# A change to a kernel

A Trainium2 kernel in raw Bass. Each change is traced through the code before it is run; then its result is given, and at the end why.

## The kernel

This version passes the check below. Parts that the changes do not touch are left out, as marked.

~~~python
from contextlib import ExitStack
import concourse.bass as bass
from concourse import mybir
F32 = mybir.dt.float32
ALU = mybir.AluOpType
ACT = mybir.ActivationFunctionType
AX = mybir.AxisListType
P = 128
N = 256
NB = N // P
LAST = N - 2
C0 = 16
# ... lines 13 to 25 stand in the diff
SLOTS2 = 8
LEVELS = 4
NEAR = 1e-12
DEFLATE = 0.45 * 8 * 2.0 ** -24 / 2 ** 0.5
def gnn_spectral_kernel(nc, x, adj, g_w1, g_w2, g_w3, s_w1, s_b1, s_w2, s_b2, out):
# ... lines 31 to 40 left out
    with ExitStack() as ctx:
        def sb(name, shape):
            return ctx.enter_context(nc.sbuf_tensor(name, shape, F32))
# ... lines 44 to 50 left out
        cut = sb("cut", [P, KS])
        cut0 = sb("cut0", [P, C0])
        points0 = sb("points0", [P, C0])
        cnt0 = sb("cnt0", [P, C0])
        found0 = sb("found0", [P, NB, 4])
        index = sb("index", [P, NB])
# ... lines 57 to 60 left out
        v2 = sb("v2", [P, F])
        c1 = sb("c1", [P, 1])
        c2 = sb("c2", [P, F])
        mhalf = sb("mhalf", [P, NB])
# ... lines 65 to 71 stand in the diff
        A = sb("A", [P, NB, N])
        tmp = sb("tmp", [P, NB, N])
        QT = sb("QT", [P, NB, N])
        V = sb("V", [P, NB, N])
# ... lines 76 to 91 left out
        root_s = sb("root_s", [P, 2])
        sc = sb("sc", [P, 12])
        Eb = sb("Eb", [P, N])
        Db = sb("Db", [P, N])
# ... lines 96 to 105 stand in the diff
        lo = sb("lo", [P, NB])
        step = sb("step", [P, 1])
        lam = sb("lam", [P, NB])
        ext = sb("ext", [P, 8])
# ... lines 110 to 120 stand in the diff
        early = sb("early", [P, 2 * N])
# ... lines 122 to 132 stand in the diff
        lev = sb("lev", [P, 6, NB, 16])
        sgn = sb("sgn", [P, 4, NB])
        thr = sb("thr", [P, 2])
        T = sb("T", [P, NB, N])
# ... lines 137 to 181 left out
        diag_ready, diag_rows, tri_v, sturm_v, vec_v = sem("diag_ready"), sem("diag_rows"), sem("tri_v"), sem("sturm_v"), sem("vec_v")
# ... lines 183 to 188 left out
        w_ready, ln2_p, bias_rows = sem("w_ready"), sem("ln2_p"), sem("bias_rows")
        unit, evac, x1_ready, x1_saved = sem("unit"), sem("evac"), sem("x1_ready"), sem("x1_saved")
        ln2_v, h2_ready = sem("ln2_v"), sem("h2_ready")
        turned, turned_saved, projected, proj_saved = (
# ... lines 193 to 199 stand in the diff
        def blocks(k0):
# ... lines 201 to 215 stand in the diff
        NU = len(UNITS)
        AT = {n: i for i, n in enumerate(UNITS)}
        SIZE = {"agg": 4, "hid": 4, "agg2": 4, "hid2": 8, "g3": 16, "res": 4}
        PARTS = {"agg": 1, "hid": 1, "agg2": 1, "hid2": 2, "g3": 4, "res": 1}
# ... lines 220 to 234 stand in the diff
            return [i for i, m in slot if m == (2 if UNITS[i][0] == "hid" else SIZE[UNITS[i][0]]) - 1]
        @block.sync
        def _(sp):
            sp.dma_start(adj_sb[:, :, :], adj.rearrange("(b p) n -> p b n", p=P)).then_inc(load_adj, 16)
# ... lines 239 to 242 left out
            sp.dma_start(c2[:, :], s_b2.rearrange("(o n) -> o n", o=1).to_broadcast([P, F])).then_inc(load_w, 16)
            def load(dst, sems, pair):
                for j in range(2):
                    sp.dma_start(dst[:, j, :, :], xrows[bass.ds(2 * pair + j, 1), :, :, :]
                                 .rearrange("o p b f -> p (o b) f")).then_inc(sems[j], 16)
            def save_pair(pair):
                sp.wait_ge(x1_ready, 2 * pair + 3)
                for j in range(2):
                    sp.dma_start(x1rows[bass.ds(2 * pair + j, 1), :, :, :].rearrange("o p b f -> p (o b) f"),
# ... lines 252 to 257 left out
            with sp.Fori(0, PAIRS - 2) as t:
# ... lines 259 to 264 left out
            def load_one(b, slot):
                sp.dma_start(xin[:, slot, :, :], x1rows[bass.ds(b, 1), :, :, :]
                             .rearrange("o p b f -> p (o b) f")).then_inc(load_x1[slot], 16)
            def store_one(b, slot):
                sp.wait_ge(fin_ready, b + 2)
                sp.dma_start(outrows[bass.ds(b, 1), :, :, :].rearrange("o p b f -> p (o b) f"),
# ... lines 271 to 275 left out
            with sp.Fori(0, B // SLOTS2 - 1) as t:
# ... lines 277 to 282 left out
        def _(pool):
# ... lines 284 to 289 left out
            for i, value in enumerate((-1.0 / F, 1.0 / F, LN_EPS, -1.0)):
                pool.memset(coef[:, i, :], value).then_inc(consts, 1)
            for i, first in enumerate(FROM_ONE):
                pool.memset(primer[:, i:i + 1], 0.0).then_inc(first, 1)
            pool.wait_ge(consts, 10)
            pool.affine_select(out=ident[:, :, :], in_=ident[:, :, :], compare_op=ALU.not_equal, fill=1.0, base=0,
                               pattern=[[P, NB], [-1, N]], channel_multiplier=1).then_inc(consts, 1)
            pool.affine_select(out=below[:, :, :], in_=below[:, :, :], compare_op=ALU.is_gt, fill=0.0, base=0,
                               pattern=[[P, NB], [-1, N]], channel_multiplier=1).then_inc(consts, 1)
            pool.iota(cut[:, :], pattern=[[1, KS]], base=1, channel_multiplier=0,
                      allow_small_or_imprecise_dtypes=True).then_inc(consts, 1)
            pool.iota(cut0[:, :], pattern=[[1, C0]], base=1, channel_multiplier=C0,
                      allow_small_or_imprecise_dtypes=True).then_inc(consts, 1)
            pool.iota(index[:, :], pattern=[[P, NB]], base=0, channel_multiplier=1,
                      allow_small_or_imprecise_dtypes=True).then_inc(consts, 1)
            pool.wait_ge(consts, CONSTS)
            def keep_reflector(k, b0):
                pool.wait_ge(v_ready, k + 1)
                pool.tensor_copy(Eb[:, bass.ds(k, 1)], sc[:, 4:5])
                pool.tensor_copy(V[:, b0:NB, bass.ds(k, 1)].squeeze(2), v[:, b0:NB]).then_inc(v_saved, 1)
# ... lines 310 to 326 left out
                pool.wait_ge(load_xr[j], 16 * pair + 16)
                pool.wait_ge(evac, NU * pair + AT["res", j, 0] + 2)
                pool.tensor_tensor(xres[:, j, :, :], xres[:, j, :, :], res[:, j, :, :], ALU.add).then_inc(x1_ready, 1)
# ... lines 330 to 336 stand in the diff
                        if s in LN_AT:
                            ln_minus_mean(t + 1, LN_AT.index(s))
                        if s - 2 in LN_AT:
                            ln_scale(t + 1, LN_AT.index(s - 2))
# ... lines 341 to 346 left out
            for l in range(TREE):
# ... lines 348 to 350 left out
                pool.affine_select(out=first_halves, in_=whole, compare_op=ALU.is_ge, fill=0.0, base=-half,
# ... lines 352 to 354 left out
                pool.affine_select(out=first_halves, in_=first_halves, compare_op=ALU.is_ge, fill=0.0,
                                   base=2 * half - 1, pattern=[[2 * half, P // (2 * half)], [0, half]],
# ... lines 357 to 359 left out
            for l in range(TREE):
                pool.tensor_tensor(crossed[:, l, :, :], gramV[:, :, :],
                                   halves[:, l, :].unsqueeze(1).to_broadcast([P, 2, P]), ALU.mult).then_inc(crossed_s, 1)
            with pool.Fori(WITH_STEPS, PAIRS - 1) as t:
# ... lines 364 to 380 left out
            with pool.Fori(0, PAIRS) as t:
# ... lines 382 to 384 left out
        def _(act):
# ... lines 386 to 418 left out
                    act.wait_ge(x1_ready, 2 * pair + j + 1)
                act.activation(dst.rearrange("p a n -> p (a n)"), ring[i % 4][:, :],
                               ACT.Relu if stage in ("hid", "hid2") else ACT.Copy).then_inc(evac, 1)
# ... lines 422 to 429 stand in the diff
                        step_root(k, columns(k0))
                        for i in completed(work_beside[s - 1][1]) if s else []:
                            evacuate(t, i)
                        for j, at in enumerate(LN_AT):
                            if 0 <= s - at < 6 and (s - at) % 2 == 0:
                                LN[(s - at) // 2](t + 1, j)
                        for i in completed(work_beside[s][0]):
                            evacuate(t, i)
                    for i in completed(work_beside[-1][1]):
# ... lines 439 to 463 left out
            def pair_body(pair, more, joins=False):
                for f, (i, part, parts) in enumerate(FRAGS):
# ... lines 466 to 473 left out
            with act.Fori(WITH_STEPS, FIRST_ROUND) as t:
                pair_body(t, True)
            pair_body(FIRST_ROUND, True, True)
            with act.Fori(FIRST_ROUND + 1, PAIRS - 2) as t:
# ... lines 478 to 507 left out
            with act.Fori(0, B // SLOTS2 - 1) as t:
# ... lines 509 to 513 left out
        def _(dve):
            count = [0]
            def link(ins):
                count[0] += 1
                ins.then_inc(setup_v, 1)
                dve.wait_ge(setup_v, count[0])
# ... lines 520 to 528 left out
            link(dve.tensor_reduce(small[:, 0, :], A[:, :, :], AX.X, ALU.add))
            link(dve.tensor_tensor(tmp[:, :, :], adjT[:, :, :], adj_sb[:, :, :], ALU.add))
            link(dve.tensor_reduce(small[:, 1, :], tmp[:, :, :], AX.X, ALU.add))
            link(dve.tensor_tensor(small[:, 1, :], small[:, 1, :], small[:, 0, :], ALU.subtract))
            dve.tensor_scalar(small[:, 2, :], small[:, 1, :], 1e-30, None, ALU.max).then_inc(deg_ready, 1)
            dve.wait_ge(deg_root, 1)
            link(dve.reciprocal(small[:, 4, :], small[:, 3, :]))
# ... lines 536 to 552 left out
            def householder(k, k0, bl):
                b0, c0 = bl[0], columns(k0)
                def done(i):
                    dve.wait_ge(house_v, HOUSE * k + i + 1)
                def at(ins):
                    ins.then_inc(house_v, 1)
                half, inv_len, h_, beta, inv_h, head, scaled, uq, turn_w = (sc[:, i:i + 1] for i in range(1, 10))
                square, length = root_s[:, 0:1], root_s[:, 1:2]
                here = bass.ds(k + 1, 1)
                alpha = xr[:, here]
                done(0)
                dve.wait_ge(xrow, k + 1)
                at(dve.tensor_copy(xr[:, c0:N], p_x[:, c0:N]))
                done(1)
# ... lines 567 to 569 left out
                at(ins)
                at(dve.tensor_scalar(half, alpha, 0.0, 0.5, ALU.is_ge, ALU.subtract))
                dve.wait_ge(root, k + 1)
                at(dve.reciprocal(inv_len, length))
                done(3)
                at(dve.tensor_tensor(scaled, length, half, ALU.mult))
                at(dve.tensor_tensor(uq, square, half, ALU.mult))
                done(6)
                dve.wait_ge(v_saved, k + 1)
                at(dve.scalar_tensor_tensor(beta, inv_len, uq, scaled, ALU.mult, ALU.add))
                done(7)
                dve.scalar_tensor_tensor(qcol[:, b0:NB], A[:, b0:NB, here].squeeze(2), beta, pc[:, b0:NB],
                                         ALU.mult, ALU.add).then_inc(q_ready, 1)
                dve.scalar_tensor_tensor(v[:, b0:NB], ident[:, b0:NB, here].squeeze(2), beta, xc[:, b0:NB],
                                         ALU.mult, ALU.add).then_inc(v_ready, 1)
                at(dve.tensor_scalar(h_, alpha, beta, beta, ALU.add, ALU.mult))
                at(dve.tensor_scalar(head, alpha, beta, None, ALU.add))
                at(dve.tensor_scalar(alpha, alpha, beta, None, ALU.add))
                done(8)
                at(dve.reciprocal(inv_h, h_))
                done(11)
                dve.wait_ge(v_ready, k + 1)
                at(dve.tensor_scalar(vn[:, b0:NB], v[:, b0:NB], inv_h, -1.0, ALU.mult, ALU.mult))
                dve.wait_ge(q_ready, k + 1)
                at(dve.tensor_scalar(qn[:, b0:NB], qcol[:, b0:NB], inv_h, -1.0, ALU.mult, ALU.mult))
                dve.wait_ge(qrow, k + 1)
                at(dve.scalar_tensor_tensor(prods[:, NB - 1, c0:N], p_q[:, c0:N], 1.0, xr[:, c0:N],
                                            ALU.mult, ALU.mult, accum_out=uq))
                done(13)
                at(dve.scalar_tensor_tensor(col[:, b0:NB], vn[:, b0:NB], p_q[:, here],
                                            A[:, b0:NB, here].squeeze(2), ALU.mult, ALU.add))
                done(14)
                at(dve.tensor_scalar(turn_w, uq, inv_h, inv_h, ALU.mult, ALU.mult))
                done(16)
                at(dve.scalar_tensor_tensor(w[:, b0:NB], v[:, b0:NB], turn_w, qn[:, b0:NB], ALU.mult, ALU.add))
                done(17)
                at(dve.scalar_tensor_tensor(col[:, b0:NB], w[:, b0:NB], head, col[:, b0:NB], ALU.mult, ALU.add))
                done(18)
                dve.tensor_tensor(xc[:, b0:NB], col[:, b0:NB], below[:, b0:NB, here].squeeze(2),
# ... lines 609 to 612 left out
                at(ins)
                done(19)
                for b in bl:
                    ins = dve.scalar_tensor_tensor(A[:, b, c0:N], xr[:, c0:N], w[:, b:b + 1], A[:, b, c0:N],
                                                   ALU.mult, ALU.add)
# ... lines 618 to 624 stand in the diff
            for k in TAIL:
                householder(k, k, range(NB - 1, NB))
            dve.wait_ge(house_v, HOUSE * LAST + 1)
            dve.tensor_tensor(tmp[:, :, :], A[:, :, :], ident[:, :, :], ALU.mult).then_inc(diag_ready, 1)
            dve.wait_ge(diag_rows, 1)
            link(dve.tensor_copy(Db[:, :], p_q[:, 0:N]))
# ... lines 631 to 633 left out
            link(dve.tensor_tensor(ne2[:, :], Eb[:, :], Eb[:, :], ALU.mult))
            link(dve.tensor_scalar(ne2[:, :], ne2[:, :], 1e-30, -1.0, ALU.max, ALU.mult))
# ... lines 636 to 639 left out
            link(dve.tensor_tensor(tmp[:, 0, :], Db[:, :], pad[:, :], ALU.subtract))
            link(dve.tensor_tensor(tmp[:, 1, :], Db[:, :], pad[:, :], ALU.add))
            link(dve.tensor_reduce(ext[:, 0:1], tmp[:, 0, :], AX.X, ALU.min))
            link(dve.tensor_reduce(ext[:, 1:2], tmp[:, 1, :], AX.X, ALU.max))
            link(dve.tensor_tensor(ext[:, 2:3], ext[:, 1:2], ext[:, 0:1], ALU.subtract))
            link(dve.tensor_scalar(ext[:, 3:4], ext[:, 2:3], 5e-4, 1e-6, ALU.mult, ALU.add))
            link(dve.tensor_tensor(ext[:, 4:5], ext[:, 0:1], ext[:, 3:4], ALU.subtract))
# ... lines 647 to 693 stand in the diff
                link(dve.scalar_tensor_tensor(dgs[:, :], gramV[:, a, :], 1.0, ident[:, 0, 0:P], ALU.mult, ALU.mult,
                                              accum_out=dg[:, a:a + 1]))
            link(dve.tensor_scalar(dg[:, 0:2], dg[:, 0:2], 0.5, 1e-36, ALU.mult, ALU.max))
            link(dve.reciprocal(dg[:, 2:4], dg[:, 0:2]))
# ... lines 698 to 702 left out
            for q in range(4):
                for a in range(NB):
                    ins = dve.tensor_scalar(flat(tmp), ps[q][:, :], index[:, a:a + 1], None, ALU.is_le, ALU.add,
                                            accum_out=found0[:, a, q:q + 1])
                    link(ins)
# ... lines 708 to 735 stand in the diff
            dve.wait_ge(t_saved, JOINS)
            lam_all = lam[:, :].unsqueeze(1).to_broadcast([P, N, NB])
# ... lines 738 to 769 stand in the diff
            link(dve.tensor_reduce(gmin[:, :], gam[:, :, :].rearrange("p i a -> p a i"), AX.X, ALU.min))
            for b in range(NB):
                link(dve.tensor_scalar(hot[:, b, :], gam[:, :, b], gmin[:, b:b + 1], None, ALU.is_equal))
            link(dve.tensor_scalar(pad[:, :], Eb[:, :], -1.0, None, ALU.mult))
            link(dve.memset(mul_up[:, :, :], 0.0))
            link(dve.memset(mul_dn[:, :, :], 0.0))
            for b in range(NB):
                link(dve.tensor_tensor(mul_up[:, b, 0:N - 1], Rfb[:, 0:N - 1, b], pad[:, 0:N - 1], ALU.mult))
                link(dve.tensor_tensor(mul_dn[:, b, 1:N], Rfb[:, 0:N - 1, NB + b][:, ::-1], pad[:, 0:N - 1], ALU.mult))
            for b in range(NB):
                link(dve.tensor_tensor_scan(up[:, b, ::-1], mul_up[:, b, ::-1], hot[:, b, ::-1], 0.0, ALU.mult, ALU.add))
                link(dve.tensor_tensor_scan(dn[:, b, :], mul_dn[:, b, :], hot[:, b, :], 0.0, ALU.mult, ALU.add))
            link(dve.tensor_tensor(Z[:, :, :], up[:, :, :], dn[:, :, :], ALU.add))
            link(dve.tensor_tensor(Z[:, :, :], Z[:, :, :], hot[:, :, :], ALU.subtract))
            link(dve.tensor_tensor(Zsq[:, :, :], Z[:, :, :], Z[:, :, :], ALU.mult))
            dve.tensor_reduce(nrm[:, 0, :], Zsq[:, :, :], AX.X, ALU.add).then_inc(z_root_in, 1)
            dve.wait_ge(z_root, 1)
            link(dve.reciprocal(nrm[:, 2, :], nrm[:, 1, :]))
# ... lines 788 to 790 left out
            for b in range(NB):
                link(dve.tensor_tensor(T[:, b, :], ident[:, b, :], Db[:, :], ALU.mult))
# ... lines 793 to 798 left out
            for b in range(NB):
                link(dve.tensor_scalar(delta[:, b, :], lamrow[:, :], lam[:, b:b + 1], None, ALU.subtract))
            link(dve.tensor_tensor(tmp[:, :, :], delta[:, :, :], delta[:, :, :], ALU.mult))
            link(dve.tensor_scalar(tmp[:, :, :], tmp[:, :, :], NEAR, None, ALU.add))
            link(dve.reciprocal(winv[:, :, :], tmp[:, :, :]))
# ... lines 804 to 807 left out
            for n in range(REFINE):
                dve.wait_ge(gram, 2 * n + 1)
                link(dve.tensor_copy(flat(up), ps[2][:, :]))
                dve.tensor_tensor(flat(R), flat(ident), ps[1][:, :], ALU.subtract).then_inc(tz_ready, 1)
# ... lines 812 to 825 left out
            for level in range(LEVELS, -1, -1):
                nodes = 2 ** level
                size = N // nodes
                mass = lev[:, 0, :, 0:nodes]
                link(dve.tensor_reduce(mass, Zsq[:, :, :].rearrange("p a (m s) -> p a m s", s=size), AX.X, ALU.add))
                link(dve.tensor_reduce(sgn[:, 0, :], mass, AX.X, ALU.max))
                link(dve.tensor_tensor(mass, mass, sgn[:, 0, :].unsqueeze(2).to_broadcast([P, NB, nodes]),
                                       ALU.is_equal))
                t1, t2 = lev[:, 1, :, 0:nodes], lev[:, 2, :, 0:nodes]
                if level == LEVELS:
                    link(dve.tensor_tensor(t1, Z[:, :, 0:N:size], mass, ALU.mult))
                    link(dve.tensor_reduce(sgn[:, 1, :], t1, AX.X, ALU.add))
# ... lines 838 to 840 left out
                m = size // 2
                link(dve.tensor_tensor(t1, Z[:, :, m - 1:N:size], Eabs[:, m - 1:N:size].unsqueeze(1)
                                       .to_broadcast([P, NB, nodes]), ALU.mult))
                link(dve.tensor_tensor(t2, Z[:, :, m:N:size], Eb[:, m - 1:N:size].unsqueeze(1)
                                       .to_broadcast([P, NB, nodes]), ALU.mult))
                link(dve.tensor_tensor(t1, t1, t2, ALU.add))
                link(dve.tensor_tensor(t1, t1, mass, ALU.mult))
                link(dve.tensor_reduce(sgn[:, 1, :], t1, AX.X, ALU.add))
                link(dve.tensor_scalar(sgn[:, 2, :], sgn[:, 1, :], 0.0, 2.0, ALU.is_lt, ALU.mult))
# ... lines 850 to 852 left out
                link(dve.tensor_tensor(sgn[:, 2, :], sgn[:, 2, :], sgn[:, 3, :], ALU.subtract))
# ... lines 854 to 867 left out
            link(dve.tensor_reduce(usum[:, :], U[:, :, :], AX.X, ALU.add))
            for b in range(NB):
                link(dve.tensor_scalar(shift[:, b, :], c2[:, :], usum[:, b:b + 1], None, ALU.mult))
            def statistics(j, slot, turn):
                dve.wait_ge(load_x1[slot], 16 * turn + 16)
# ... lines 873 to 881 left out
            def save_spec(pair, j):
                dve.wait_ge(spectral, 2 * pair + j + 1)
                dve.tensor_tensor(spec[:, j, :, :],
                                  p2[j][1][:, NB * HS:2 * NB * HS].rearrange("p (a d) -> p a d", a=NB),
                                  floor.unsqueeze(1).to_broadcast([P, NB, HS]), ALU.max).then_inc(spec_saved, 1)
# ... lines 887 to 893 left out
            def body(pair, q, more, turn):
# ... lines 895 to 898 left out
                if more:
                    after = (q + 2) % (SLOTS2 // 2)
                    dve.wait_ge(ln2_v, 4 * NB * (pair + 2))
                    for j in range(2):
                        statistics(j, 2 * after + j, turn + (q + 2) // (SLOTS2 // 2))
# ... lines 904 to 923 left out
            with dve.Fori(0, B // SLOTS2 - 1) as t:
# ... lines 925 to 929 left out
        def _(pe):
# ... lines 931 to 937 left out
            def row(dst, col, bl):
                for b in bl:
                    ins = pe.transpose(dst[:, P * b:P * b + P], col(b).to_broadcast([P, P]), ident[:, 0, 0:P])
# ... lines 941 to 943 left out
            def group(dst, terms):
                return [(dst, a, b, n == 0, n == len(terms) - 1) for n, (a, b) in enumerate(terms)]
            def unit_matmuls(i):
# ... lines 947 to 949 left out
                if stage == "agg":
                    return sum([group(half[f], [(h[:, j, b, P * f:P * f + P], weightT[:, b, :]) for b in range(NB)])
# ... lines 952 to 954 left out
                if stage == "agg2":
                    return sum([group(half[c], [(hid[:, j, b, P * (2 * q + c):P * (2 * q + c) + P], weightT[:, b, :])
                                                for b in range(NB)]) for c in range(2)], [])
                if stage == "hid2":
                    return sum([group(half[c], [(w2[:, d, P * (2 * q + c):P * (2 * q + c) + P], agg2T[:, j, d, :])
                                                for d in range(H1B)]) for c in range(2)], [])
                if stage == "g3":
                    return sum([group(half[m], [(hid2T[:, j, d, P * m:P * m + P], w3[:, d, :]) for d in range(H2B)])
                                for m in range(NB)], [])
                return sum([group(half[m], [(weightT[:, b, P * m:P * m + P], g3[:, j, b, :]) for b in range(NB)])
                            for m in range(NB)], [])
            BEFORE = {"hid": "agg", "agg2": "hid", "hid2": "agg2", "g3": "hid2", "res": "g3"}
            def unit_waits(pair, i):
                stage, j, _ = UNITS[i]
# ... lines 969 to 971 left out
                else:
                    need = max(n for n, (st, jj, _) in enumerate(UNITS) if st == BEFORE[stage] and jj == j)
                    pe.wait_ge(evac, NU * pair + max(need, i - 4) + 2)
            def work(pair, i, first, last):
                if first == 0:
                    unit_waits(pair, i)
                mms = unit_matmuls(i)
                for dst, a, b, start, stop in mms[first:last]:
                    ins = pe.matmul(dst, a, b, start=start, stop=stop)
                if last == len(mms):
# ... lines 982 to 988 left out
                row(p_x, lambda b: xc[:, b:b + 1], bl).then_inc(xrow, 1)
            def step_q(k, bl):
                pe.wait_ge(q_ready, k + 1)
# ... lines 992 to 1000 stand in the diff
                        step_x(k, bl)
                        for i, m in work_beside[s][0]:
                            work(t, i, m, m + 1)
                        step_q(k, bl)
                        for i, m in work_beside[s][1]:
# ... lines 1006 to 1012 left out
            pe.matmul(p_x[:, 5:6], A[:, NB - 1, N - 2:N - 1].to_broadcast([P, P]), ident[:, NB - 1, N - 1:N],
# ... lines 1014 to 1019 left out
            for n, (b, a) in enumerate(((0, 0), (1, 0), (1, 1))):
                ins = pe.transpose(ps[2][:, P * n:P * n + P], V[:, b, P * a:P * a + P], ident[:, 0, 0:P])
            ins.then_inc(gram_v, 1)
            with pe.Fori(WITH_STEPS, FIRST_ROUND) as t:
# ... lines 1024 to 1026 left out
            for c in range(C0):
                ins = pe.transpose(ps[c // 4][:, P * (c % 4):P * (c % 4) + P], cnt0[:, c:c + 1].to_broadcast([P, P]),
# ... lines 1029 to 1051 left out
            def first_rows(_):
                pe.wait_ge(t_saved, 2 * TREE)
                pe.matmul(ps[0][:, 0:N], Tt[:, 0, 0, :], VT[:, 0:2, :].rearrange("p a n -> p (a n)"), start=True, stop=True).then_inc(t_made, 1)
            def first_applied(_):
# ... lines 1056 to 1060 left out
            def second_rows(_):
                pe.wait_ge(t_saved, 2 * TREE + 2)
                pe.matmul(ps[0][:, 0:N], V[:, 1, P:2 * P], QT[:, 1, :], start=True, stop=True).then_inc(t_made, 1)
            def second_solved(_):
                pe.wait_ge(t_saved, 2 * TREE + 3)
                pe.matmul(ps[0][:, N:2 * N], Tt[:, 0, 1, :], M2[:, :], start=True, stop=True).then_inc(t_made, 1)
            def second_applied(_):
# ... lines 1068 to 1072 left out
            for f in range(len(FRAGS)):
# ... lines 1074 to 1076 left out
                fragment(FIRST_ROUND, f)
            with pe.Fori(FIRST_ROUND + 1, PAIRS - 2) as t:
# ... lines 1079 to 1100 left out
            def ztz(n):
                pe.wait_ge(tz_ready, n + 1)
                product(ps[0], Zt, up).then_inc(gram, 1)
# ... lines 1104 to 1107 left out
            def eigenvectors(_):
# ... lines 1109 to 1111 left out
                pe.matmul(ps[3][:, N:2 * N], c1[:, 0:1].to_broadcast([P, P]), v2[:, :], start=True, stop=True)
                pe.transpose(ps[3][:, 0:P], c1[:, 0:1].to_broadcast([P, P]), ident[:, 0, 0:P]).then_inc(bias_rows, 1)
# ... lines 1114 to 1116 left out
            BETWEEN = dict(zip(range(REFINE_AT, 2 * len(FRAGS), REFINE_EVERY), between))
# ... lines 1118 to 1136 left out
            def second(pair, s, more):
                for j in range(2):
                    pe.wait_ge(turned_saved, 2 * pair + j + 1)
                    run(sum([group(p2[j][1][:, HS * r:HS * r + HS],
                                   [(h2T[:, j, f, P * r:P * r + P], v1[:, f, :]) for f in range(FB)])
                             for r in range(NB)], [])).then_inc(projected, 1)
                for j in range(2):
                    pe.wait_ge(proj_saved, 2 * pair + j + 1)
                    run(sum([group(p2[j][1][:, HS * (NB + m):HS * (NB + m) + HS],
# ... lines 1146 to 1153 left out
                for j in range(2):
                    pe.wait_ge(back_saved, 2 * pair + j + 1)
                    pe.wait_ge(fin_ready, 2 * pair + 1)
                    run(sum([group(p2[j][3][:, F * m:F * m + F], [(backT[:, j, P * m:P * m + P], v2[:, :])])
# ... lines 1158 to 1160 left out
            with pe.Fori(0, PAIRS // 2 - 1) as t:
# ... lines 1162 to 1167 left out
def kernel(**inputs):
# ... lines 1169 to 1174 left out
    for name in _INS:
        a = _np.ascontiguousarray(inputs[name])
        arrays[f"in_{name}_dram"] = a
        args.append(nc.dram_tensor(f"in_{name}_dram", a.shape, _mybir.dt.from_np(a.dtype), kind="ExternalInput").ap())
    for i, (shape, dtype) in enumerate(_OUTS):
        dt = _mybir.dt.from_np(_np.dtype(dtype))
        args.append(nc.dram_tensor(f"out_{i}_dram", shape, dt, kind="ExternalOutput").ap())
# ... lines 1182 to 1184 left out
~~~

## The check

Each version is built for the chip and then run in the instruction-level simulator with its race detector on. The run must end, and the outputs must be finite and agree with the reference within bounds. A version can fail by a data race, a semaphore race, a deadlock, NaN or inf, wrong values, a read of memory that it has not written, or a refusal by the build. The simulator fills memory that was never written with NaN and refuses most reads of bytes that still belong to an earlier tile.

## Change 1, to the kernel above

~~~diff
--- before.py
+++ after.py
@@ -13,13 +13,10 @@
 KS = 20
 ROUNDS = 2
 REFINE = 2
-UNROLL = 15
+ROUNDS_OF = 16
+TWO_WAY = P // ROUNDS_OF
 LN_EPS = 1e-5
 HOUSE = 20
-TURN = 4 * UNROLL + 4
-STURM0 = TURN * ((N - 1) // UNROLL) + 5
-STURM = STURM0 + 4
-VTURN = 3 * UNROLL + 4
 CONSTS = 15
 TREE = 7
 JOINS = 2 * TREE + 5
@@ -65,7 +62,6 @@
         coef = sb("coef", [P, 4, NB])
         tiny = sb("tiny", [P, 1])
         pad = sb("pad", [P, N])
-        guard = sb("guard", [P, 2 * NB])
         adj_sb = sb("adj_sb", [P, NB, N])
         adjT = sb("adjT", [P, NB, N])
         weightT = sb("weightT", [P, NB, N])
@@ -96,10 +92,9 @@
         ne2 = sb("ne2", [P, N])
         Eabs = sb("Eabs", [P, N])
         points = sb("points", [P, NB, KS])
-        piv = sb("piv", [P, UNROLL + 1, NB * KS])
-        negs = sb("negs", [P, UNROLL, NB * KS])
-        nec = sb("nec", [P, UNROLL])
-        pinv = sb("pinv", [P, NB * KS])
+        negs = sb("negs", [P, ROUNDS_OF * 2 * NB * KS])
+        pinv = sb("pinv", [P, 2, NB * KS])
+        meet = sb("meet", [P, 3, NB * KS])
         cnt = sb("cnt", [P, NB * KS])
         below_j = sb("below_j", [P, NB, KS])
         found = sb("found", [P, NB])
@@ -110,11 +105,8 @@
         before_y = sb("before_y", [P, 2 * N])
         Y = before_y[:, :].rearrange("p (n b) -> p n b", b=NB)
         Gn, Rn = before_y[:, 0:N].rearrange("p (a n) -> p a n", a=2), before_y[:, N:2 * N]
-        qc = sb("qc", [P, UNROLL + 1, 2 * NB])
-        rc = sb("rc", [P, UNROLL, 2 * NB])
-        nefc = sb("nefc", [P, UNROLL, 2 * NB])
         shared = sb("shared", [P, 12 * N])
-        NEfb, Qfb, Rfb = (shared[:, 4 * N * i:4 * N * i + 4 * N].rearrange("p (n c) -> p n c", c=2 * NB) for i in range(3))
+        Qfb, Rfb = (shared[:, 4 * N * i:4 * N * i + 4 * N].rearrange("p (n c) -> p n c", c=2 * NB) for i in range(2))
         crossed = shared[:, 0:TREE * N].rearrange("p (l a n) -> p l a n", l=TREE, a=2)
         VT = shared[:, TREE * N + TREE * P:12 * N].rearrange("p (a n) -> p a n", a=3)
         halves = shared[:, TREE * N:TREE * N + TREE * P].rearrange("p (l n) -> p l n", l=TREE)
@@ -122,11 +114,9 @@
         gam = early[:, :].rearrange("p (n b) -> p n b", b=NB)
         M2, Xn = early[:, 0:N], early[:, N:2 * N]
         gmin = sb("gmin", [P, NB])
-        hot = sb("hot", [P, NB, N])
-        mul_up = sb("mul_up", [P, NB, N])
-        mul_dn = sb("mul_dn", [P, NB, N])
-        up = sb("up", [P, NB, N])
-        dn = sb("dn", [P, NB, N])
+        ahead = sb("ahead", [P, 5 * NB * N])
+        hot, mul_up, mul_dn, up, dn = (ahead[:, NB * N * i:NB * N * (i + 1)].rearrange("p (b n) -> p b n", b=NB)
+                                       for i in range(5))
         Z = sb("Z", [P, NB, N])
         Zsq = sb("Zsq", [P, NB, N])
         nrm = sb("nrm", [P, 6, NB])
@@ -193,7 +183,7 @@
             sem("turned"), sem("turned_saved"), sem("projected"), sem("proj_saved"))
         spectral, spec_saved, back, back_saved = sem("spectral"), sem("spec_saved"), sem("back"), sem("back_saved")
         s_out, fin_ready, shifted, stored = sem("s_out"), sem("fin_ready"), sem("shifted"), sem("stored")
-        LN_AT = (2, 8)
+        LN_AT = (1, 5)
         FROM_ONE = (v_saved, house_v, sturm_v, vec_v, evac, x1_ready, fin_ready)
         primer = sb("primer", [P, len(FROM_ONE)])
         block = ctx.enter_context(nc.Block())
@@ -201,15 +191,14 @@
             return range(1 if k0 + 1 >= P else 0, NB)
         def columns(k0):
             return max(k0, P) if k0 + 1 >= P else k0
-        WIDE, LONG, NARROW = (7, 4), (7, 3), (5, 3)
-        GROUPS = [(0, 2, 14, WIDE), (2, 4, 14, WIDE), (4, 6, 14, WIDE), (6, 8, 14, WIDE), (8, 9, 15, LONG),
-                  (9, 11, 18, NARROW), (11, 13, 18, NARROW), (13, 16, 18, NARROW)]
+        GROUPS = [(0, 3, 10, 0.64), (3, 7, 11, 0.64), (7, 10, 12, 0.64), (10, 11, 12, 0.64), (11, 12, 13, 0.64),
+                  (12, 19, 13, 0.62), (19, 21, 14, 0.62)]
         WITH_STEPS = GROUPS[-1][1]
         FIRST_STEP = [sum((b - a) * n for a, b, n, _ in GROUPS[:g]) for g in range(len(GROUPS))]
         TAIL = range(FIRST_STEP[-1] + (GROUPS[-1][1] - GROUPS[-1][0]) * GROUPS[-1][2], LAST)
         PAIRS = B // 2
         REFINE_AT, REFINE_EVERY, TURN_AT, VECTORS_AT = 14, 4, 56, 60
-        FIRST_ROUND = WITH_STEPS + 4
+        FIRST_ROUND = WITH_STEPS + 2
         UNITS = [(s, j, q) for s, parts in
                  (("agg", 1), ("hid", NB), ("agg2", H1B // 2), ("hid2", H2B // 2), ("g3", 1), ("res", 1))
                  for j in range(2) for q in range(parts)]
@@ -220,15 +209,13 @@
         FRAGS = [(i, p, PARTS[st]) for i, (st, _, _) in enumerate(UNITS) for p in range(PARTS[st])]
         WORK = [(i, m, SIZE[st] // (2 if st == "hid" else SIZE[st])) for i, (st, _, _) in enumerate(UNITS)
                 for m in range(2 if st == "hid" else SIZE[st])]
-        def beside(steps, slots):
-            filled = [[[] for _ in slots] for _ in range(steps)]
-            at_slot, room = 0, slots[0]
+        def beside(steps, share):
+            filled = [([], []) for _ in range(steps)]
+            total, done = sum(size for _, _, size in WORK), 0
             for i, m, size in WORK:
-                while room <= 0:
-                    at_slot += 1
-                    room += slots[at_slot % len(slots)]
-                filled[at_slot // len(slots)][at_slot % len(slots)].append((i, m))
-                room -= size
+                step, place = divmod(done * steps / total, 1)
+                filled[int(step)][int(place >= share)].append((i, m))
+                done += size
             return filled
         REFLECTORS_AT = 10
         def completed(slot):
@@ -330,7 +317,7 @@
             for j in range(2):
                 ln_minus_mean(0, j)
                 ln_scale(0, j)
-            for (first, last, steps, slots), k0 in zip(GROUPS, FIRST_STEP):
+            for (first, last, steps, share), k0 in zip(GROUPS, FIRST_STEP):
                 with pool.Fori(first, last) as t:
                     for s in range(steps):
                         keep_reflector(steps * t + (k0 - steps * first) + s, blocks(k0)[0])
@@ -422,8 +409,8 @@
             for j in range(2):
                 for part in LN:
                     part(0, j)
-            for (first, last, steps, slots), k0 in zip(GROUPS, FIRST_STEP):
-                work_beside = beside(steps, slots)
+            for (first, last, steps, share), k0 in zip(GROUPS, FIRST_STEP):
+                work_beside = beside(steps, share)
                 with act.Fori(first, last) as t:
                     for s in range(steps):
                         k = steps * t + (k0 - steps * first) + s
@@ -618,7 +605,7 @@
                 at(ins)
             dve.wait_ge(house_v, 1)
             dve.tensor_tensor(xc[:, :], A[:, :, 0], below[:, :, 0], ALU.mult).then_inc(col_ready, 1)
-            for (first, last, steps, slots), k0 in zip(GROUPS, FIRST_STEP):
+            for (first, last, steps, share), k0 in zip(GROUPS, FIRST_STEP):
                 with dve.Fori(first, last) as t:
                     for s in range(steps):
                         householder(steps * t + (k0 - steps * first) + s, k0, blocks(k0))
@@ -647,47 +634,62 @@
             for b in range(NB):
                 link(dve.tensor_copy(lo[:, b:b + 1], ext[:, 4:5]))
             link(dve.scalar_tensor_tensor(step[:, :], ext[:, 3:4], 2.0, ext[:, 2:3], ALU.mult, ALU.add))
-            def sturm_counts(base, pts, chains, width):
-                W = chains * width
+            sturm = [1]
+            def sturm_counts(pts, W):
+                size = ROUNDS_OF * 2 * W
+                piv = [ahead[:, size * i:size * i + size].rearrange("p (c d w) -> p c d w", c=ROUNDS_OF, d=2)
+                       for i in range(2)]
+                signs = negs[:, 0:size].rearrange("p (c d w) -> p c d w", c=ROUNDS_OF, d=2)
                 def at(ins):
                     ins.then_inc(sturm_v, 1)
-                dve.wait_ge(sturm_v, base)
-                at(dve.tensor_scalar(piv[:, UNROLL, 0:W], pts, Db[:, 0:1], -1.0, ALU.subtract, ALU.mult))
-                at(dve.memset(negs[:, :, 0:W], 0.0))
-                dve.wait_ge(sturm_v, base + 2)
-                at(dve.tensor_scalar(negs[:, 0, 0:W], piv[:, UNROLL, 0:W], 0.0, None, ALU.is_lt))
-                with dve.Fori(0, (N - 1) // UNROLL) as g:
-                    turn = base + 3 + TURN * g
-                    dve.wait_ge(sturm_v, turn)
-                    at(dve.tensor_scalar(nec[:, :], ne2[:, bass.ds(g * UNROLL, UNROLL)], 1.0, None, ALU.mult))
-                    at(dve.tensor_copy(piv[:, 0, 0:W], piv[:, UNROLL, 0:W]))
-                    dve.wait_ge(sturm_v, turn + 2)
-                    at(dve.tensor_tensor(piv[:, 1:UNROLL + 1, 0:W],
-                                         Db[:, bass.ds(g * UNROLL + 1, UNROLL)].unsqueeze(2)
-                                         .to_broadcast([P, UNROLL, W]),
-                                         pts.unsqueeze(1).to_broadcast([P, UNROLL, W]), ALU.subtract))
-                    for c in range(UNROLL):
-                        for a in range(chains):
-                            lane = slice(a * width, a * width + width)
-                            dve.wait_ge(sturm_v, turn + 3 + (4 * c - chains + a + 1 if c else 0))
-                            ins = dve.reciprocal(pinv[:, lane], piv[:, c, lane])
-                            ins.then_inc(sturm_v, 2 // chains)
-                        for a in range(chains):
-                            lane = slice(a * width, a * width + width)
-                            dve.wait_ge(sturm_v, turn + 3 + 4 * c + (a + 1) * 2 // chains)
-                            ins = dve.scalar_tensor_tensor(piv[:, c + 1, lane], pinv[:, lane], nec[:, c:c + 1],
-                                                           piv[:, c + 1, lane], ALU.mult, ALU.add)
-                            ins.then_inc(sturm_v, 2 // chains)
-                    dve.wait_ge(sturm_v, turn + TURN - 1)
-                    at(dve.scalar_tensor_tensor(negs[:, :, 0:W], piv[:, 1:UNROLL + 1, 0:W], 0.0, negs[:, :, 0:W],
-                                                ALU.is_lt, ALU.add))
-                dve.wait_ge(sturm_v, base + STURM0 - 2)
-                at(dve.tensor_reduce(cnt[:, 0:W], negs[:, :, 0:W].rearrange("p i c -> p c i"), AX.X, ALU.add))
+                    sturm[0] += 1
+                    return sturm[0]
+                def minus_points(g):
+                    i, n = ROUNDS_OF * g, ROUNDS_OF if g < TWO_WAY else 1
+                    for d, diag in ((0, Db[:, i:i + n]), (1, Db[:, N - n - i:N - i][:, ::-1])):
+                        ins = dve.tensor_tensor(piv[g % 2][:, 0:n, d, :],
+                                                diag.unsqueeze(2).to_broadcast([P, n, W]),
+                                                pts.unsqueeze(1).to_broadcast([P, n, W]), ALU.subtract)
+                        made = at(ins)
+                    return made
+                dve.wait_ge(sturm_v, sturm[0])
+                at(dve.memset(signs, 0.0))
+                ready = minus_points(0)
+                pivot_made, counted = [ready, ready], ready
+                for g in range(TWO_WAY):
+                    for c in range(ROUNDS_OF):
+                        if c == 2:
+                            dve.wait_ge(sturm_v, counted)
+                            minus_points(g + 1)
+                        i = ROUNDS_OF * g + c
+                        here = piv[g % 2][:, c, :, :]
+                        there = piv[g % 2][:, c + 1, :, :] if c + 1 < ROUNDS_OF else piv[(g + 1) % 2][:, 0, :, :]
+                        inverse_made = [0, 0]
+                        for d in range(2):
+                            dve.wait_ge(sturm_v, pivot_made[d])
+                            inverse_made[d] = at(dve.reciprocal(pinv[:, d, 0:W], here[:, d, :]))
+                        for d, off in ((0, i), (1, N - 2 - i)):
+                            dve.wait_ge(sturm_v, inverse_made[d])
+                            pivot_made[d] = at(dve.scalar_tensor_tensor(
+                                there[:, d, :], pinv[:, d, 0:W], ne2[:, off:off + 1], there[:, d, :],
+                                ALU.mult, ALU.add))
+                    counted = at(dve.scalar_tensor_tensor(signs, piv[g % 2], 0.0, signs, ALU.is_lt, ALU.add))
+                down, up_ = piv[TWO_WAY % 2][:, 0, 0, :], piv[(TWO_WAY - 1) % 2][:, ROUNDS_OF - 1, 1, :]
+                at(dve.tensor_tensor(meet[:, 0, 0:W], down, up_, ALU.add))
+                dve.wait_ge(sturm_v, sturm[0])
+                at(dve.tensor_scalar(meet[:, 1, 0:W], pts, Db[:, P:P + 1], -1.0, ALU.subtract, ALU.mult))
+                at(dve.tensor_reduce(cnt[:, 0:W], signs.rearrange("p c d w -> p w (c d)"), AX.X, ALU.add))
+                dve.wait_ge(sturm_v, sturm[0])
+                at(dve.scalar_tensor_tensor(meet[:, 2, 0:W], up_, 0.0, cnt[:, 0:W], ALU.is_lt, ALU.subtract))
+                at(dve.tensor_tensor(meet[:, 1, 0:W], meet[:, 0, 0:W], meet[:, 1, 0:W], ALU.is_lt))
+                dve.wait_ge(sturm_v, sturm[0])
+                at(dve.tensor_tensor(cnt[:, 0:W], meet[:, 1, 0:W], meet[:, 2, 0:W], ALU.subtract))
+                dve.wait_ge(sturm_v, sturm[0])
             link(dve.tensor_scalar(step[:, :], step[:, :], 1.0 / (P * C0 + 1), None, ALU.mult))
             dve.scalar_tensor_tensor(points0[:, :], cut0[:, :], step[:, 0:1], ext[:, 4:5].to_broadcast([P, C0]),
                                      ALU.mult, ALU.add).then_inc(sturm_v, 1)
-            sturm_counts(2, points0[:, :], 1, C0)
-            dve.wait_ge(sturm_v, STURM0 + 1)
+            sturm[0] += 1
+            sturm_counts(points0[:, :], C0)
             dve.tensor_copy(cnt0[:, :], cnt[:, 0:C0]).then_inc(cnt_ready, 1)
             dve.wait_ge(gram_saved, 1)
             for a in range(2):
@@ -708,28 +710,16 @@
             dve.tensor_reduce(found[:, :], found0[:, :, :], AX.X, ALU.add).then_inc(found_ready, 1)
             dve.wait_ge(found_ready, 1)
             link(dve.scalar_tensor_tensor(lo[:, :], found[:, :], step[:, 0:1], lo[:, :], ALU.mult, ALU.add))
-            with dve.Fori(0, ROUNDS) as r:
-                base = r * STURM + STURM0 + 1
-                def done(i):
-                    dve.wait_ge(sturm_v, base + i)
-                def at(ins):
-                    ins.then_inc(sturm_v, 1)
-                done(0)
-                dve.tensor_scalar(step[:, :], step[:, :], 1.0 / (KS + 1), None, ALU.mult).then_inc(sturm_v, 1)
-                done(1)
-                at(dve.scalar_tensor_tensor(points[:, :, :], cut[:, :].unsqueeze(1).to_broadcast([P, NB, KS]),
-                                            step[:, 0:1], lo[:, :].unsqueeze(2).to_broadcast([P, NB, KS]),
-                                            ALU.mult, ALU.add))
-                sturm_counts(base + 2, points[:, :, :].rearrange("p a c -> p (a c)"), NB, KS)
-                M = STURM0 + 1
-                done(M)
-                at(dve.tensor_tensor(below_j[:, :, :], cnt[:, 0:NB * KS].rearrange("p (a c) -> p a c", a=NB),
-                                     index[:, :].unsqueeze(2).to_broadcast([P, NB, KS]), ALU.is_le))
-                done(M + 1)
-                at(dve.tensor_reduce(found[:, :], below_j[:, :, :], AX.X, ALU.add))
-                done(M + 2)
-                at(dve.scalar_tensor_tensor(lo[:, :], found[:, :], step[:, 0:1], lo[:, :], ALU.mult, ALU.add))
-            dve.wait_ge(sturm_v, STURM * ROUNDS + STURM0 + 1)
+            for r in range(ROUNDS):
+                link(dve.tensor_scalar(step[:, :], step[:, :], 1.0 / (KS + 1), None, ALU.mult))
+                link(dve.scalar_tensor_tensor(points[:, :, :], cut[:, :].unsqueeze(1).to_broadcast([P, NB, KS]),
+                                              step[:, 0:1], lo[:, :].unsqueeze(2).to_broadcast([P, NB, KS]),
+                                              ALU.mult, ALU.add))
+                sturm_counts(points[:, :, :].rearrange("p a c -> p (a c)"), NB * KS)
+                link(dve.tensor_tensor(below_j[:, :, :], cnt[:, :].rearrange("p (a c) -> p a c", a=NB),
+                                       index[:, :].unsqueeze(2).to_broadcast([P, NB, KS]), ALU.is_le))
+                link(dve.tensor_reduce(found[:, :], below_j[:, :, :], AX.X, ALU.add))
+                link(dve.scalar_tensor_tensor(lo[:, :], found[:, :], step[:, 0:1], lo[:, :], ALU.mult, ALU.add))
             dve.scalar_tensor_tensor(lam[:, :], step[:, 0:1].to_broadcast([P, NB]), 0.5, lo[:, :],
                                      ALU.mult, ALU.add).then_inc(lam_ready, 1)
             dve.wait_ge(lam_ready, 1)
@@ -738,32 +728,26 @@
             link(dve.tensor_tensor(Y[:, :, :], Db[:, :].unsqueeze(2).to_broadcast([P, N, NB]), lam_all, ALU.subtract))
             link(dve.tensor_copy(Qfb[:, :, 0:NB], Y[:, :, :]))
             link(dve.tensor_copy(Qfb[:, :, NB:2 * NB], Y[:, ::-1, :]))
-            link(dve.tensor_copy(NEfb[:, 0:N - 1, 0:NB], ne2[:, 0:N - 1].unsqueeze(2).to_broadcast([P, N - 1, NB])))
-            link(dve.tensor_copy(NEfb[:, 0:N - 1, NB:2 * NB],
-                                 ne2[:, 0:N - 1][:, ::-1].unsqueeze(2).to_broadcast([P, N - 1, NB])))
-            with dve.Fori(0, (N - 1) // UNROLL) as g:
-                turn = VTURN * g + 1
-                dve.wait_ge(vec_v, turn)
-                dve.tensor_scalar(qc[:, :, :], Qfb[:, bass.ds(g * UNROLL, UNROLL + 1), :], 1.0, None,
-                                  ALU.mult).then_inc(vec_v, 1)
-                dve.tensor_scalar(nefc[:, :, :], NEfb[:, bass.ds(g * UNROLL, UNROLL), :], 1.0, None,
-                                  ALU.mult).then_inc(vec_v, 1)
-                for c in range(UNROLL):
-                    def done(j):
-                        dve.wait_ge(vec_v, turn + 2 + 3 * c + j)
-                    done(0)
-                    dve.reciprocal(rc[:, c, :], qc[:, c, :]).then_inc(vec_v, 1)
-                    done(1)
-                    dve.scalar_tensor_tensor(guard[:, :], rc[:, c, :], 1e20, nefc[:, c, :],
-                                             ALU.min, ALU.mult).then_inc(vec_v, 1)
-                    done(2)
-                    dve.tensor_tensor(qc[:, c + 1, :], qc[:, c + 1, :], guard[:, :], ALU.add).then_inc(vec_v, 1)
-                dve.wait_ge(vec_v, turn + VTURN - 2)
-                dve.tensor_scalar(Qfb[:, bass.ds(g * UNROLL + 1, UNROLL), :], qc[:, 1:UNROLL + 1, :], 1.0, None,
-                                  ALU.mult).then_inc(vec_v, 1)
-                dve.tensor_scalar(Rfb[:, bass.ds(g * UNROLL, UNROLL), :], rc[:, :, :], 1e20, None,
-                                  ALU.min).then_inc(vec_v, 1)
-            dve.wait_ge(vec_v, VTURN * ((N - 1) // UNROLL) + 1)
+            chains = [slice(0, NB), slice(NB, 2 * NB)]
+            for i in range(N - 1):
+                for d, lane in enumerate(chains):
+                    if i:
+                        dve.wait_ge(vec_v, 4 * i - 1 + d)
+                    dve.reciprocal(Rfb[:, i, lane], Qfb[:, i, lane]).then_inc(vec_v, 1)
+                for d, (lane, off) in enumerate(zip(chains, (i, N - 2 - i))):
+                    dve.wait_ge(vec_v, 4 * i + 2 + d)
+                    dve.scalar_tensor_tensor(Qfb[:, i + 1, lane], Rfb[:, i, lane], ne2[:, off:off + 1],
+                                             Qfb[:, i + 1, lane], ALU.mult, ALU.add).then_inc(vec_v, 1)
+            dve.wait_ge(vec_v, 4 * (N - 1) + 1)
+            RF, QF = Rfb[:, 0:N - 1, :], Qfb[:, 1:N, :]
+            link(dve.tensor_scalar(RF, RF, 1e20, None, ALU.min))
+            for lane, offs, diag in ((chains[0], ne2[:, 0:N - 1], Y[:, :, :]),
+                                     (chains[1], ne2[:, 0:N - 1][:, ::-1], Y[:, ::-1, :])):
+                link(dve.tensor_tensor(QF[:, :, lane], RF[:, :, lane],
+                                       offs.unsqueeze(2).to_broadcast([P, N - 1, NB]), ALU.mult))
+                link(dve.tensor_tensor(QF[:, :, lane], QF[:, :, lane], diag[:, 1:N, :], ALU.add))
+            link(dve.reciprocal(RF, Qfb[:, 0:N - 1, :]))
+            link(dve.tensor_scalar(RF, RF, 1e20, None, ALU.min))
             link(dve.tensor_tensor(gam[:, :, :], Qfb[:, :, 0:NB], Y[:, :, :], ALU.subtract))
             link(dve.tensor_tensor(gam[:, :, :], gam[:, :, :], Qfb[:, ::-1, NB:2 * NB], ALU.add))
             link(dve.tensor_tensor(gam[:, :, :], gam[:, :, :], gam[:, :, :], ALU.mult))
@@ -992,9 +976,9 @@
                 row(p_q, lambda b: qcol[:, b:b + 1], bl).then_inc(qrow, 1)
             pe.wait_ge(load_w, 16 * 7)
             pe.wait_ge(w_ready, 1)
-            for (first, last, steps, slots), k0 in zip(GROUPS, FIRST_STEP):
+            for (first, last, steps, share), k0 in zip(GROUPS, FIRST_STEP):
                 bl = blocks(k0)
-                work_beside = beside(steps, slots)
+                work_beside = beside(steps, share)
                 with pe.Fori(first, last) as t:
                     for s in range(steps):
                         k = steps * t + (k0 - steps * first) + s
~~~

### Trace

1. Hunks in order, without judgement.
 - Constants: `ROUNDS_OF = 16`, `TWO_WAY = 8`; the TURN/STURM/VTURN constants go.
 - Buffers: `guard`, `nec`, `qc`, `rc`, `nefc`, `NEfb` go; `negs`, `pinv` grow; `meet` is new; `piv` moves into `ahead`, which also holds hot, mul_up, mul_dn, up, dn; `Qfb`, `Rfb` move to `shared` 0..8N.
 - `LN_AT = (1, 5)`, new `GROUPS`, `FIRST_ROUND`, and `beside` by share (PE, ACT, Pool, DVE loops).
 - `sturm_counts` unrolled from both ends, on `sturm_v`; the rounds unrolled with `link`.
 - The vector recurrence unrolled on `vec_v`, then a cleanup pass.

2. Space. Removed floats per partition: 4 + 640 + 600 + 15 + 40 + 64 + 60 + 60 = 1483. Added: 1280 + 80 + 120 = 1480. `ahead` has 2560, the sum of its five old parts. SBUF does not grow. Two `piv` halves of 16·2·40 = 1280 fill `ahead` exactly.

3. Groups. Steps: 30, 44, 36, 12, 13, 91, 28, so FIRST_STEP = 0, 30, 74, 110, 122, 135, 226 and the end is 254 = LAST. TAIL is empty and k covers 0..253. The group at 122 crosses k = 127 with both blocks, which only keeps more rows; `xr` is zero at columns up to k, so finished diagonals stay. At 135 only block 1 remains, with c0 = 135. Pairs run 0..20 without a gap. B stands in left-out lines, so the range after FIRST_ROUND = 23 cannot be checked.

4. Can the new work placement deadlock PE against ACT? PE does `step_x`, slot 0, `step_q`, slot 1; ACT evacuates slot 1 in the next step after `step_root`, and that of the last step at the end of the trip. Except in a trip's last step, a unit that starts in the same slot 1 in which its dependency finishes would block. The sizes give a total of 144 (agg 8, hid 16, agg2 16, hid2 64, g3 32, res 8). By `max(need, i - 4)`, the closest pairs are agg 0 (last entry at 3) to hid (start 8), and g3 of j = 1 (last entry at 135) to its res (start 140); the others are at least 9 apart. The widest slot 1 is 14.4·0.36 = 5.18, with 10 steps. There 3 and 8 lie in slot 0 of step 0 (below 9.216), and 135 lies in slot 0 of step 9 (129.6 to 138.8) with 140 in slot 1. The other groups have a narrower slot 1, under 5. No cycle.

5. LN at 1 and 5. ACT parts fall at steps 1, 3, 5 and 5, 7, 9, and the shortest group has steps 0..9. At step 5 j = 0 comes first, so the order by j is kept. Does LN of the next pair overtake agg? Agg ends at position 8, under 10.29, so in step 0; `xrow` of step 1 is posted after it on PE, and the Trainium skill's TensorE page has matmuls complete in program order. Pool at step 1 waits on `v_ready`, which follows that row. Closed on the printed lines.

6. Aliases. `Qfb`/`Rfb` are written after `dve.wait_ge(t_saved, JOINS)`, and the old three tensors covered 0..12N after that same wait. The printed uses of hot, mul_up, mul_dn, up, dn on DVE come after the Sturm work on the same queue, linked; `ztz` reads `up` on PE behind `tz_ready`.

7. Sturm counters, first trip. The primer gives 1, `points0` 2, the memset 3, `minus_points(0)` 4 and 5. c = 0: reciprocals wait 5 and post 6, 7; the updates wait 6, 7 and post 8, 9. c = 1: waits 8, 9. c = 2: waits `counted` = 5, then `minus_points(1)` posts into the other half. From g = 1 that wait covers the previous `signs` sum, the last reader of that half. Each reciprocal waits `pivot_made[d]`, which covers its producer. The `signs` sum of a group reads 16 entries whose last was waited for at c = 15. Good inside the loop.

8. Arithmetic of the meeting. At g = 7, c = 15, i = 127: d = 0 makes pivot 128 with `ne2[127]`; d = 1 uses off = 127. `minus_points(8)` supplies Db[128] and Db[127]. `up_` is index 128. The sign of down + up − (Db[128] − x), minus the already counted sign of `up_`, is the twisted count. Values are right.

9. Who orders `down` before its reader? The tail of g = 7 is: reciprocals n, n+1; update d = 0, which writes `down`, posts n+2; update d = 1 waits n+1 and posts n+3; `counted` posts n+4 without a wait; then `at(dve.tensor_tensor(meet[:, 0, 0:W], down, up_, ALU.add))`, also without a wait. The strongest wait before it is n+1. `dve.wait_ge(sturm_v, sturm[0])` comes only after this read. So the read of `down` is not ordered with its write by any semaphore. The VectorE page of the Trainium skill says that DRAIN does not make a same-engine read after write safe; it also measured that one intervening DVE op removes the stale read on silicon, which helps the values but is not an ordering that a detector must accept.

10. The vector recurrence. Does `vec_v` start at 1? It is in FROM_ONE, and the old `turn = VTURN * g + 1` agrees. i = 0: reciprocals post 2, 3; the updates wait `4 * i + 2 + d` = 2, 3 and post 4, 5. i = 1: the reciprocal reads `Qfb[:, 1, lane]`, made at 4 (d = 0) and 5 (d = 1), but `dve.wait_ge(vec_v, 4 * i - 1 + d)` waits for 3 and 4. The needed value is 4i + d, so each wait is one short. Middle, i = 100: needs 400, waits 399, which is only the other chain's reciprocal. Last, i = 254: needs 1016, waits 1015. The final wait 4·255 + 1 = 1021 is right. Every reciprocal after the first therefore reads a pivot whose write nothing orders, with at most one instruction between.

11. Could the race detector treat a DVE pair with something between as ordered? The old Sturm chains also had another chain's instruction between producer and reader, and waited `4 * c - chains + a + 1`, the exact producer; householder's `done(14)` waits exactly for `uq` with `col` issued between. These two places therefore do not rely on such an ordering, which does not prove that the detector forbids it.

12. Remaining places. The cleanup is linked throughout: clamp, product per lane, add of the diagonal, reciprocal, clamp; `Rfb` has N − 1 entries, as the readers use. The broadcasts and the reversed slice keep their free-dimension shapes. The unguarded reciprocal could meet a zero pivot only on special data.

13. Weighing. Two same-engine reads lack an ordering: `down` into `meet`, met first, and the recurrence with its wait one short in 254 trips for both chains. Both are fixed by the code, not by the schedule. Deadlock, space and values close. The forecast is a data race on DVE in SBUF, first at the `meet` sum; the remaining chance is a detector that accepts an intervening instruction.

Verdict before the run: it fails with a data race (chance of passing: 16 in 100).

### Result

The version failed with a data race.

~~~text
RaceCondition: Single-core race (core 0)
READ(ahead) without proper synchronization with prior op WRITE(ahead) which is DVE instruction #6831, but this READ is only synchronized with DVE instructions through #6830.
Prior Instruction I-11688 : DVE TensorScalarPtr wait:S[sturm_v]>=537 out=[dt.float32@ahead_set:[[2560, 128], [1, 16]]] in=[dt.float32@pinv_set:[[80, 128], [1, 16]], dt.float32@ne2_set+127:[[256, 128], [1, 1]], dt.float32@ahead_set:[[2560, 128], [1, 16]]] op0=AluOpType.mult reverse0=False op1=AluOpType.add reverse1=False apply_transpose=False is_tensor_scalar_addr=False is_scalar_tensor_tensor=True is_tensor_tensor_scan=False negate_second_output=False  update:S[sturm_v]++1
Current Instruction I-11692 : DVE TensorTensor out=[dt.float32@meet_set:[[120, 128], [1, 16]]] in=[dt.float32@ahead_set:[[2560, 128], [1, 16]], dt.float32@ahead_set+1008:[[2560, 128], [1, 16]]] op=AluOpType.add  update:S[sturm_v]++1
~~~

## Trying a fix

Step 9 found it: I-11688 (`sturm_v>=537`, #6831) writes `down`; I-11692 sums it with `up_` (+1008), synchronized only through #6830, the second reciprocal. The sum needs a wait for `sturm[0]`, 541. Step 10's short `vec_v` wait is the same slip and needs `4 * i + d`.

~~~diff
--- before.py
+++ after.py
@@ -676,4 +676,5 @@
                     counted = at(dve.scalar_tensor_tensor(signs, piv[g % 2], 0.0, signs, ALU.is_lt, ALU.add))
                 down, up_ = piv[TWO_WAY % 2][:, 0, 0, :], piv[(TWO_WAY - 1) % 2][:, ROUNDS_OF - 1, 1, :]
+                dve.wait_ge(sturm_v, sturm[0])
                 at(dve.tensor_tensor(meet[:, 0, 0:W], down, up_, ALU.add))
                 dve.wait_ge(sturm_v, sturm[0])
@@ -733,5 +734,5 @@
                 for d, lane in enumerate(chains):
                     if i:
-                        dve.wait_ge(vec_v, 4 * i - 1 + d)
+                        dve.wait_ge(vec_v, 4 * i + d)
                     dve.reciprocal(Rfb[:, i, lane], Qfb[:, i, lane]).then_inc(vec_v, 1)
                 for d, (lane, off) in enumerate(zip(chains, (i, N - 2 - i))):
~~~

The new wait stands after `counted`, so it covers both last pivots and the final `signs`; no increment is added and later counts stay. In the recurrence the update of trip i - 1 posts exactly 4i + d, already issued, so neither wait can deadlock, and the end stays 1021. Remaining risk lies in left-out lines: another user of `ahead` or `shared`, or the pairs after `FIRST_ROUND`. A pass is the likelier end. Chance of passing: 80 in 100.

The patched version passed the check.

The pass confirms both waits together; neither hunk was run alone, so the `vec_v` one is not proven separately, and the patched version was not run on a chip. The patch cures the fault. The cause's "needs a wait for `sturm[0]`, 541" is too strong: `down` is posted at 539. Waiting for 541 also orders the sum behind the last `signs` pass, which it does not need. Both unrolled recurrences stay.

## Why change 1 failed

Deciding rule, from the message: a same-engine read on DVE needs a wait that covers its writer, or an explicit drain between them; issue order on DVE does not count. Before the change, `dve.wait_ge(sturm_v, base + STURM0 - 2)` stood after the loop and covered its last writes. The same rule holds for each `Qfb` pivot; the old `done(0)` covered the pivots, which then stood in `qc`.

On a chip (not run), the Trainium skill's VectorE page measured that one intervening DVE op removes the stale read. Two stand here, so probably only the checker objects to this pair.

The trace in hindsight. Step 9 decided it. The result settles the doubt of step 11: an intervening DVE instruction does not satisfy the detector, since two stood between.

Step 10's second fault recounts: the pivot for i, d is posted at 4i + d, the wait was for `4 * i - 1 + d`. The patched version has `4 * i + d` and so lacks it; no message reported it, because the run stopped earlier.

Step 3 left the range after FIRST_ROUND open, as B is not printed. Step 5 leans on left-out LN parts and step 6 on partly left-out code. The patched version passed with all of these as they stand.

To carry over. When code whose reads are ordered by counts on a semaphore is rewritten, as here by unrolling on VectorE, recount for each read, the one just after the loop included, whether a wait reaches the value its last writer posts.
